# A change to a kernel

A Trainium2 kernel in Tile for eight cores. Each change is traced through the code before it is run; then its result is given, and at the end why.

## The inputs

From the reference program:

~~~python
kernel_name = 'mk_conv_preact_d2_conv_nhwc768_r2_94e408'
~~~

The reference program's inputs, by name, type and shape, before any split over the cores:

~~~text
x: bfloat16 [4, 32, 32, 384]
L0_conv_in_proj_w: bfloat16 [384, 384]
L0_conv_conv_w: bfloat16 [192, 1, 3, 3]
L0_conv_conv_b: bfloat16 [192]
L0_conv_x_proj_w: bfloat16 [4, 56, 192]
L0_conv_dt_projs_w: bfloat16 [4, 192, 24]
L0_conv_dt_projs_b: bfloat16 [4, 192]
L0_conv_A_logs: bfloat16 [768, 16]
L0_conv_Ds: bfloat16 [768]
L0_conv_out_norm_g: bfloat16 [192]
L0_conv_out_norm_b: bfloat16 [192]
L0_conv_out_proj_w: bfloat16 [384, 192]
L1_conv_w_qkv: bfloat16 [384, 1152]
L1_conv_b_qkv: bfloat16 [1152]
L1_conv_w_proj: bfloat16 [384, 384]
L1_conv_b_proj: bfloat16 [384]
L1_conv_rel_pos_h: bfloat16 [95, 32]
L1_conv_rel_pos_w: bfloat16 [95, 32]
~~~

## The kernel

This version passes the check below. Parts that the changes do not touch are left out, as marked.

~~~python
import ml_dtypes
import numpy as np
import concourse.bass as bass
import concourse.tile as tile
from concourse import mybir
from concourse.libnrt import PhysicalAddress, logical_to_physical_core_id
from concourse.replica_groups import get_dma_mask_from_physical
F32 = mybir.dt.float32
BF = mybir.dt.bfloat16
AF = mybir.ActivationFunctionType
ALU = mybir.AluOpType
AX = mybir.AxisListType
PSUM = bass.MemoryType.PSUM
GROUPS = [list(range(8))]
def input_shard_spec():
    return {
        "x": (("core_a", "core_b"), None, None, None),
        "L0_conv_dt_projs_w": (None, "hbm", None),
        "L0_conv_dt_projs_b": (None, "hbm"),
    }
def _np_consts():
    bf = ml_dtypes.bfloat16
# ... lines 23 to 59 left out
def kernel(tc, ins, outs):
    nc = tc.nc
    out = outs[0]
    V, S, G, T, Y = nc.vector, nc.scalar, nc.gpsimd, nc.tensor, nc.sync
# ... lines 64 to 68 left out
    with ExitStack() as es:
        P = es.enter_context(tc.tile_pool(name="pers", bufs=1))
        W = es.enter_context(tc.tile_pool(name="work", bufs=2))
        esC = ExitStack()
        C = esC.enter_context(tc.tile_pool(name="scanp", bufs=1))
        esA = ExitStack()
        A = esA.enter_context(tc.tile_pool(name="pa", bufs=1))
        PS = es.enter_context(tc.tile_pool(name="ps", bufs=1, space=PSUM))
        bigs = {}
        def big_pool(name, bufs):
            if "es" in bigs:
                bigs["es"].close()
            bigs["es"] = ExitStack()
            bigs["pool"] = bigs["es"].enter_context(tc.tile_pool(name=name, bufs=1, space=PSUM, reuse_waits="tile"))
            bigs["bufs"] = bufs
        big_pool("ps_a", 2)
        es.callback(lambda: bigs["es"].close())
        def big(name):
            return bigs["pool"].tile([128, 1024], F32, name=name, tag="big", bufs=bigs["bufs"])
        def small(name):
            return PS.tile([128, 512], F32, name=name, tag="small", bufs=3)
        def opst(name):
            return PS.tile([128, 512], F32, name=name, tag="ops", bufs=1)
        def mm(o, l, r, start=True, stop=True):
            return T.matmul(o, l, r, start=start, stop=stop)
        xtok = A.tile([128, 8, 384], BF, name="xtok")
# ... lines 95 to 97 left out
        ident = P.tile([128, 128], BF, name="ident")
        S.dma_start(out=ident[:], in_=consts["ident"][:])
        grp = P.tile([128, 3, 32], F32, name="grp")
        S.dma_start(out=grp[:], in_=consts["grp"][:])
        grpt = P.tile([32, 384], F32, name="grpt")
        S.dma_start(out=grpt[:], in_=consts["grpt"][:])
        w1 = A.tile([96, 2, 2, 384], BF, name="w1")
        wi = ins["L0_conv_in_proj_w"].rearrange("(g h p) c -> h p g c", g=2, h=2)
        cw = A.tile([96, 2, 9], BF, name="cw")
        cwv = ins["L0_conv_conv_w"].rearrange("d a y x -> d (a y x)")
        vecs = P.tile([96, 3, 2], BF, name="vecs")
        xpw = A.tile([112, 2, 2, 96], BF, name="xpw")
        xpv = ins["L0_conv_x_proj_w"].rearrange("k c d -> (k c) d").rearrange("(q m) d -> m q d", q=2)
        xpd = A.tile([24, 2, 4, 96], BF, name="xpd")
        wo = C.tile([128, 3, 2, 96], BF, name="wo")
        wov = ins["L0_conv_out_proj_w"].rearrange("(i p) d -> p i d", p=128)
        hs = ((0, half), (1, other))
        def vec_load(q, nm):
            for s, hv in hs:
                Y.dma_start(out=vecs[:, q, s:s + 1], in_=ins[nm].rearrange("(d o) -> d o", o=1)[bass.ds(hv * 96, 96), :])
        for s, hv in hs:
            Y.dma_start(out=w1[:, s, :, :], in_=wi[bass.ds(hv, 1), :, :, :])
        for s, hv in hs:
            Y.dma_start(out=cw[:, s, :], in_=cwv[bass.ds(hv * 96, 96), :])
        dtw = A.tile([96, 4, 24], BF, name="dtw")
        Y.dma_start(out=dtw[:], in_=ins["L0_conv_dt_projs_w"].rearrange("k d r -> d k r"))
        for s, hv in hs:
            Y.dma_start(out=xpd[:, s, :, :], in_=ins["L0_conv_x_proj_w"].rearrange("k c d -> c k d")[0:24, :, bass.ds(hv * 96, 96)])
        for s, hv in hs:
            Y.dma_start(out=xpw[:, :, s, :], in_=xpv[:, :, bass.ds(hv * 96, 96)])
        vec_load(0, "L0_conv_conv_b")
        dtb = A.tile([96, 4], BF, name="dtb")
        Y.dma_start(out=dtb[:], in_=ins["L0_conv_dt_projs_b"].rearrange("k d -> d k"))
        alog = A.tile([12, 4, 128], BF, name="alog")
        av = ins["L0_conv_A_logs"].rearrange("r n -> (r n)").rearrange("(k h j p) -> h j k p", k=4, h=2, j=12)
        Y.dma_start(out=alog[:], in_=av[bass.ds(half, 1), :, :, :])
        dsk = A.tile([96, 4], BF, name="dsk")
        dsv = ins["L0_conv_Ds"].rearrange("(k d) -> d k", k=4)
        Y.dma_start(out=dsk[:], in_=dsv[bass.ds(half * 96, 96), :])
        for s, hv in hs:
            Y.dma_start(out=wo[:, :, s, :], in_=wov[:, :, bass.ds(hv * 96, 96)])
        sel = P.tile([128, 184], BF, name="sel")
        S.dma_start(out=sel[:], in_=consts["sel"][:])
        mhalf = P.tile([128, 8], F32, name="mhalf")
        G.memset(mhalf[:], -0.5)
        pad = A.tile([96, 2, 34, 34], BF, name="pad")
        G.memset(pad[:], 0.0)
        def group_stats(bs, fill=None, work=()):
            mv = W.tile([128, 3, 2], F32, name="mv")
            for i in range(3):
                V.bn_aggr(mv[:, i, :], bs[:, i, :, :])
            m2 = W.tile([128, 3, 1], F32, name="m2")
            V.tensor_tensor(m2[:], mv[:, :, 0:1], mv[:, :, 0:1], ALU.mult)
            V.tensor_tensor(mv[:, :, 1:2], mv[:, :, 1:2], m2[:], ALU.add)
            gp = opst("gp")
            for i in range(3):
                mm(gp[0:32, 0:2], grp[:, i, :], mv[:, i, :], start=(i == 0), stop=(i == 2))
            for f in work:
                f()
            if fill is not None:
                warm(3, fill)
            gs = W.tile([32, 4], F32, name="gs")
            V.tensor_copy(gs[:, 0:2], gp[0:32, 0:2])
            V.tensor_tensor(gs[:, 2:3], gs[:, 0:1], gs[:, 0:1], ALU.mult)
            V.scalar_tensor_tensor(gs[:, 3:4], gs[:, 1:2], 1e-5, gs[:, 2:3], ALU.add, ALU.subtract)
            G.tensor_tensor(gs[:, 1:2], gs[:, 3:4], mhalf[0:32, 0:1], ALU.pow)
            V.scalar_tensor_tensor(gs[:, 2:3], gs[:, 0:1], -1.0, gs[:, 1:2], ALU.mult, ALU.mult)
            gb = opst("gb")
            for i in range(3):
                mm(gb[:, 2 * i:2 * i + 2], grpt[:, i * 128:(i + 1) * 128], gs[:, 1:3])
            if fill is not None:
                warm(2, fill)
            rs = W.tile([128, 3, 2], F32, name="rs")
            V.tensor_copy(rs[:], gb[:, 0:6].rearrange("p (a b) -> p a b", a=3))
            return rs
        xT = P.tile([128, 3, 1024], BF, name="xT")
        bs0 = W.tile([128, 3, 2, 6], F32, name="bs")
        for n in range(2):
            for c in range(3):
                pt = small("xps")
                for i in range(4):
                    mm(pt[:, i * 128:(i + 1) * 128], xtok[:, 4 * n + i, c * 128:(c + 1) * 128], ident[:])
                V.bn_stats(bs0[:, c, n, :], pt[:])
                S.copy(xT[:, c, n * 512:(n + 1) * 512], pt[:])
        H2 = (slice(0, 512), slice(512, 1024))
        xn = A.tile([128, 3, 1024], BF, name="xn")
        def warm(n, src):
            for _ in range(n):
                pt = small("warm")
                mm(pt[:], ident[:], src)
        w1T = A.tile([128, 3, 2, 2, 96], BF, name="w1T")
        dg = A.tile([96, 2, 9, 96], BF, name="dg")
        dtT = A.tile([24, 4, 96], BF, name="dtT")
        MT = A.tile([96, 2, 4, 96], BF, name="MT")
        xpB = C.tile([96, 2, 4, 8, 16], BF, name="xpB")
        xpC = C.tile([96, 2, 4, 8, 16], BF, name="xpC")
        Acol = C.tile([128, 48], F32, name="Acol")
        dsum = A.tile([96, 1], F32, name="dsum")
        dsd = C.tile([96, 96], BF, name="dsd")
        cwf = A.tile([96, 9], F32, name="cwf")
        perm = P.tile([128, 128], BF, name="perm")
        woT = P.tile([96, 2, 384], BF, name="woT")
        def tr_w1(c):
            pt = small("w1t")
            for g in range(4):
                mm(pt[:, g * 96:(g + 1) * 96], w1[:, g // 2, g % 2, c * 128:(c + 1) * 128], ident[0:96, 0:96])
            S.copy(w1T[:, c, :, :, :], pt[:, 0:384].rearrange("p (a b c) -> p a b c", a=2, b=2))
        def diag(s):
            G.tensor_tensor(dg[:, s, :, :], ident[0:96, 0:96].unsqueeze(1).broadcast_to([96, 9, 96]),
                            cw[:, s, :].unsqueeze(2).broadcast_to([96, 9, 96]), ALU.mult)
        def tr_dt():
            pt = small("dtt")
            for k in range(4):
                mm(pt[0:24, k * 96:(k + 1) * 96], dtw[:, k, :], ident[0:96, 0:96])
            S.copy(dtT[:], pt[0:24, 0:384].rearrange("p (k d) -> p k d", k=4))
        def tr_mt(s):
            pt = small("mt")
            for k in range(4):
                mm(pt[0:96, k * 96:(k + 1) * 96], xpd[:, s, k, :], dtT[:, k, :])
            S.copy(MT[:, s, :, :], pt[0:96, 0:384].rearrange("p (k d) -> p k d", k=4))
        def tr_bc(s):
            pt = small("xpt")
            for q in range(2):
                mm(pt[0:96, q * 112:(q + 1) * 112], xpw[:, q, s, :], ident[0:112, 0:112])
            pv = pt[0:96, 0:224].rearrange("p (k c) -> p k c", k=4)
            S.copy(xpB[:, s, :, :, :], pv[:, :, 24:40].unsqueeze(2).broadcast_to([96, 4, 8, 16]))
            S.copy(xpC[:, s, :, :, :], pv[:, :, 40:56].unsqueeze(2).broadcast_to([96, 4, 8, 16]))
        def tr_a():
            pt = small("alt")
            for k in range(4):
                mm(pt[:, 12 * k:12 * k + 12], alog[:, k, :], ident[0:12, 0:12])
            V.tensor_scalar(Acol[:], pt[:, 0:48], 80.0, None, ALU.min)
        xc = C.tile([96, 2, 1024], BF, name="xc")
        xcc = C.tile([96, 2, 1024], BF, name="xcc")
        gsz = P.tile([96, 2, 1024], BF, name="gsz")
        bsz = P.tile([96, 2, 1024], BF, name="bsz")
        delta = C.tile([96, 4, 1024], BF, name="delta")
        du = C.tile([96, 4, 1024], BF, name="du")
        Br, Cr = {}, {}
        def in_proj(s, g, n):
            pt = small(f"ip{g}")
            for c in range(3):
                mm(pt[0:96, :], w1T[:, c, s, g, :], xn[:, c, H2[n]], start=(c == 0), stop=(c == 2))
            return pt
        def bc_rep(k, which, p, eng):
            src = xc if k % 2 == 0 else xcc
            wt, store = ((xpB, Br), (xpC, Cr))[which]
            if p == 0 and k % 2 == 0:
                store[k // 2] = C.tile([128, 2, 2, 512], BF, name="BC"[which] + "r", bufs=2)
            pt = (small if k < 2 else opst)(f"bc{k}")
            for s in range(2):
                mm(pt[:], wt[:, s, k, :, :].rearrange("p a b -> p (a b)"), src[:, s, p::2], start=(s == 0), stop=(s == 1))
            if eng is S:
                S.copy(store[k // 2][:, k % 2, p, :], pt[:])
            else:
                V.tensor_copy(store[k // 2][:, k % 2, p, :], pt[:])
        E = mybir.EngineType
        with tc.manual_schedule(engines={E.Activation, E.DVE, E.PE, E.Pool}):
# ... lines 256 to 275 left out
            acc = A.tile([96, 16, 32], F32, name="acc")
# ... lines 277 to 283 left out
            def xcc_copy(s):
                V.tensor_copy(xcc[:, s, :].rearrange("p (w h) -> p w h", w=32), xc[:, s, :].rearrange("p (h w) -> p w h", w=32))
# ... lines 286 to 299 left out
            def dt_proj(k):
                src = xc if k % 2 == 0 else xcc
                pt = big(f"dt{k}")
                for p in range(2):
                    for s in range(2):
                        mm(pt[0:96, H2[p]], MT[:, s, k, :], src[:, s, p::2], start=(s == 0), stop=(s == 1))
                S.activation(delta[:, k, :], pt[0:96, :], AF.Softplus, bias=dtb[:, k:k + 1])
            def du_mul(k):
                src = xc if k % 2 == 0 else xcc
                (V if k < 1 else G).tensor_tensor(du[:, k, :].rearrange("p (t m) -> p t m", t=2), delta[:, k, :].rearrange("p (t m) -> p t m", t=2),
                                                   src[:, 0, :].rearrange("p (m t) -> p t m", t=2), ALU.mult)
# ... lines 311 to 332 left out
        wq = P.tile([128, 3, 1152], BF, name="wq")
        bq = P.tile([128, 2, 6], BF, name="bq")
        wp = P.tile([128, 3, 384], BF, name="wp")
        ropeq = P.tile([128, 2, 512], BF, name="ropeq")
        ropek = P.tile([128, 2, 1024], BF, name="ropek")
        kext = P.tile([128, 12, 1024], BF, name="kext")
        relp = P.tile([64, 2, 4, 32], BF, name="relp")
        bvc = P.tile([128, 3], BF, name="bvc")
        bpr = P.tile([1, 384], BF, name="bpr")
        qext = P.tile([128, 12, 512], BF, name="qext")
        wqs = P.tile([128, 3, 2, 128], BF, name="wqs")
        cen = P.tile([96, 2, 96], BF, name="cen")
        def const_loads():
            D = Y.dma_start
# ... lines 347 to 380 left out
        one1 = P.tile([1, 128], BF, name="one1")
        G.memset(one1[:], 1.0)
        onec = P.tile([96, 1], BF, name="onec")
        G.memset(onec[:], 1.0)
        bpv = P.tile([1, 384], BF, name="bpv")
        rt = P.tile([128, 128], BF, name="rt")
# ... lines 387 to 405 left out
        def wqs_work():
            for i in range(3):
                wv = wq[:, i, 0:768].rearrange("p (b c m t) -> p b c m t", b=2, c=3, t=2)
                ws = wqs[:, i, :, :].rearrange("p b (m t) -> p b m t", t=2)
                for t in range(2):
                    S.copy(ws[:, :, :, t], wv[:, :, 0, :, 1 - t])
                yield
        def gate_work():
            for s in range(2):
                S.activation(gsz[:, s, :], gsz[:, s, :], AF.Silu)
            for s in range(2):
                S.activation(bsz[:, s, :], gsz[:, s, :], AF.Identity, scale=gcol[:, 2 + s:3 + s])
                S.activation(gsz[:, s, :], gsz[:, s, :], AF.Identity, scale=gcol[:, s:s + 1])
        gcol = C.tile([96, 4], F32, name="gcol")
        spread = C.tile([96, 1536], BF, name="spread")
        Y.dma_start(out=spread[:], in_=consts["spread"][:])
        hb = [C.tile([128, 2, 514], BF, name=f"hb{i}") for i in range(3)]
# ... lines 423 to 425 left out
        one16 = C.tile([16, 96], BF, name="one16")
        G.memset(one16[:], 1.0)
        yy = P.tile([96, 2, 512], BF, name="yy")
        scr = P.tile([1, 1], F32, name="scr")
        big_pool("ps_b", 1)
        yps = [bigs["pool"].tile([128, 512], F32, name=f"yps{p}") for p in range(2)]
        for p in range(2):
            mm(yps[p][0:96, :], dsd[:], xc[:, 0, p::2], start=True, stop=False)
        def y_acc(k, p, lhs, rhs, stop=False):
            if k % 2 == 0:
                mm(yps[p][0:96, :], lhs, rhs, start=False, stop=stop)
                return
            rv = rhs.rearrange("p (a b h) -> p b h a", a=16, b=2)
            yv = [t_[0:96, :].rearrange("p (h q a) -> p q h a", h=16, q=2) for t_ in yps]
            for b in range(2):
                mm(yv[b][:, p, :, :], lhs, rv[:, b, :, :], start=False, stop=stop)
        esA.close()
        esW = ExitStack()
        WA = esW.enter_context(tc.tile_pool(name="wa", bufs=2, reuse_waits="tile"))
        side, wside, loads = side_work(), wqs_work(), const_loads()
        E = mybir.EngineType
        NB = 24
        st = {}
        def where(b):
            dr, j = b // 12, b % 12
            F, L = (0, 1) if dr == 0 else (1, 0)
            return dr, j, F, L
        def load(b, part=None):
            dr, j, F, L = where(b)
            if part == 1:
                r = slice(8 * j, 8 * j + 8)
                Y.dma_start(out=st[b]["dur"][:], in_=du[r, 2 * dr:2 * dr + 2, :].unsqueeze(1).broadcast_to([8, 16, 2, 1024]))
                return
            dtr = WA.tile([128, 2, 1024], BF, name="dtr", bufs=2)
            dur = WA.tile([128, 2, 1024], BF, name="dur", bufs=2)
            r = slice(8 * j, 8 * j + 8)
            for t_, src in ((dtr, delta), (dur, du))[:1 if part == 0 else 2]:
                Y.dma_start(out=t_[:], in_=src[r, 2 * dr:2 * dr + 2, :].unsqueeze(1).broadcast_to([8, 16, 2, 1024]))
            st[b] = dict(dtr=dtr, dur=dur)
        def decay(b):
            dr, j, F, L = where(b)
            d = st[b]
            ds = big("dsum")
            for t in range(2):
                for p in range(2):
                    mm(ds[:, H2[t]], spread[:, 128 * j:128 * j + 128], delta[:, 2 * dr + t, H2[p]], start=(p == 0), stop=(p == 1))
            a = WA.tile([128, 2, 2, 512], BF, name="a", bufs=3)
            ap = WA.tile([128, 2, 512], F32, name="ap", bufs=3)
            for t in range(2):
                c = 12 * (2 * dr + t) + j
                S.activation(a[:, t, :, :].rearrange("p a b -> p (a b)"), d["dtr"][:, t, :], AF.Exp, scale=Acol[:, c:c + 1])
            for t in range(2):
                c = 12 * (2 * dr + t) + j
                S.activation(ap[:, t, :], ds[:, H2[t]], AF.Exp, scale=Acol[:, c:c + 1])
            d.update(a=a, ap=ap)
        def inject(b):
            dr, j, F, L = where(b)
            d = st[b]
            db = WA.tile([128, 2, 2, 512], BF, name="db", bufs=3)
            dv = d["dur"][:].rearrange("p t (a m) -> p t a m", a=2)
            for t in range(2):
                (V if b == 0 or (b == 1 and t == 0) else G).tensor_tensor(db[:, t, :, :], dv[:, t, :, :], Br[dr][:, t, :, :], ALU.mult)
            d.update(db=db)
        def fold(b):
            dr, j, F, L = where(b)
            d = st[b]
            t1 = WA.tile([128, 2, 512], BF, name="t1", bufs=2)
            V.tensor_tensor(t1[:], d["a"][:, :, L, :], d["db"][:, :, F, :], ALU.mult)
            bps = []
            for t in range(2):
                bp = small("bp")
                mm(bp[:], ident[:], t1[:, t, :], start=True, stop=False)
                mm(bp[:], ident[:], d["db"][:, t, L, :], start=False, stop=True)
                bps.append(bp)
            d["bp"] = bps
        def cross(b):
            dr, j, F, L = where(b)
            d = st[b]
            cfa = WA.tile([128, 2, 512], BF, name="cfa", bufs=2)
            V.tensor_tensor(cfa[:], d["a"][:, :, F, :], Cr[dr][:, :, F, :], ALU.mult)
            d["cfa"] = cfa
        def scan(b):
            dr, j, F, L = where(b)
            d = st[b]
            h = hb[b % 3]
            for t in range(2):
                o, x0, x1_ = h[:, t, 1:513], d["ap"][:, t, :], d["bp"][t][:]
                if dr == 0:
                    V.tensor_tensor_scan(o, x0, x1_, 0.0, ALU.mult, ALU.add)
                else:
                    V.tensor_tensor_scan(o[:, ::-1], x0[:, ::-1], x1_[:, ::-1], 0.0, ALU.mult, ALU.add)
        def emit_y(b):
            dr, j, F, L = where(b)
            d = st.pop(b)
            h = hb[b % 3]
            pv_ = slice(0, 512) if dr == 0 else slice(2, 514)
            g1 = WA.tile([128, 2, 512], BF, name="g1", bufs=2)
            g2 = WA.tile([128, 2, 512], BF, name="g2", bufs=2)
            V.tensor_tensor(g1[:], h[:, :, 1:513], Cr[dr][:, :, L, :], ALU.mult)
            V.tensor_tensor(g2[:], d["cfa"][:], h[:, :, pv_], ALU.mult)
            w = sel[:, 88 - 8 * j:184 - 8 * j]
            end = b == NB - 1
            for t, q, gg in ((1, L, g1), (1, F, g2), (0, L, g1), (0, F, g2)) if end else ((1, L, g1), (0, L, g1), (1, F, g2), (0, F, g2)):
                y_acc(2 * dr + t, q, w, gg[:, t, :], stop=end and t == 0)
                if end and t == 0:
                    (S.copy if q == L else V.tensor_copy)(yy[:, q, :], yps[q][0:96, :])
            if end:
                S.activation(scr[:], mhalf[0:1, 0:1], AF.Exp)
        dct = {}
        def direct_a(k):
            F = k // 2
            cb = WA.tile([16, 512], BF, name="cb", bufs=1)
            V.tensor_tensor(cb[:], Br[k // 2][0:16, k % 2, F, :], Cr[k // 2][0:16, k % 2, F, :], ALU.mult)
            dct[k] = opst("cb_ps")
            mm(dct[k][0:96, :], one16[:], cb[:])
        def direct_b(k):
            F = k // 2
            tm = WA.tile([96, 512], BF, name="tm", bufs=1)
            V.tensor_tensor(tm[:], dct[k][0:96, :], du[:, k, H2[F]], ALU.mult)
            y_acc(k, F, ident[0:96, 0:96], tm[:])
        with tc.manual_schedule(engines={E.Activation, E.DVE, E.PE, E.SP, E.Pool}):
# ... lines 547 to 558 left out
            inject(1)
            for b in range(NB):
                if b >= 1:
                    for _ in range(2):
                        next(loads, None)
                if b + 3 < NB:
                    load(b + 3)
                if b + 2 < NB:
                    inject(b + 2)
                if b == 1:
                    for s in range(2):
                        G.tensor_scalar(gcol[:, s:s + 1], vecs[:, 1, s:s + 1], 1.0 / 192, None, ALU.mult)
                        G.tensor_copy(gcol[:, 2 + s:3 + s], vecs[:, 2, s:s + 1])
                scan(b)
                if b + 1 < NB:
                    fold(b + 1)
                    cross(b + 1)
                if b + 2 < NB:
                    decay(b + 2)
                emit_y(b)
                if b < 8:
                    bc_rep(2 + b // 2 % 2, b // 4, b % 2, S)
                elif b < 12 or 14 <= b < 18:
                    i = b - 8 if b < 12 else b - 10
                    (direct_b if i % 2 else direct_a)(i // 2)
                else:
                    next(side, None)
                if b in (14, 15, 16):
                    next(wside)
                if b == NB - 2:
                    gate_work()
            for _ in side:
# ... lines 591 to 596 left out
        B = es.enter_context(tc.tile_pool(name="pb", bufs=1, reuse_waits="tile"))
        WB = es.enter_context(tc.tile_pool(name="wb", bufs=2, reuse_waits="tile"))
        vext = B.tile([128, 8, 12, 33], BF, name="vext")
        G.memset(vext[:, :, :, 32:33], 1.0)
        yo = B.tile([96, 2, 512], BF, name="yo")
# ... lines 602 to 606 left out
                mask = get_dma_mask_from_physical(arm.pa.phys, d)
                cc.remote_dma(yo[:], yy[:], remote_sem=cc.sems[0], pid=pa.pnc, routing_id=pa.rid, dma_engine_mask=mask)
                cc.wait_inc(cc.sems[0], bin(mask).count("1"), acquire=[yo[:]])
        man = tc.manual_schedule(engines={E.Activation, E.DVE, E.PE, E.Pool, E.SP})
        man.__enter__()
        bdh = B.tile([128, 16, 4, 32], BF, name="bdh")
        bdw = B.tile([128, 32, 4, 32], BF, name="bdw")
        V.memset(bdh[:], 0.0)
        V.memset(bdw[:], 0.0)
        for hh in range(4):
            r = slice(32 * hh, 32 * hh + 32)
            for dst, n, o, blk in ((bdh, 16, 31, (hh + 1) % 4), (bdw, 32, 64 + 31, (hh + 2) % 4)):
                b = rt[r, o:o + 1]
                V.tensor_copy(dst[r, :, blk, :], bass.AP(b.tensor, b.offset, [b.ap[0], [1, n], [-1, 32]]))
        x1 = B.tile([128, 3, 1024], BF, name="x1")
        x1q = B.tile([128, 3, 512], BF, name="x1q")
        bs1 = W.tile([128, 3, 2, 6], F32, name="bs")
        yg = B.tile([96, 2, 1024], BF, name="yg")
        yc = B.tile([96, 2, 1024], BF, name="yc")
        sq = B.tile([96, 2, 1024], BF, name="sq")
        def tok(t_, n):
            return t_[:, :, n * 256:(n + 1) * 256].rearrange("c p m -> c m p")
        ycp = [big(f"yc{n}") for n in range(2)]
        for n in range(2):
            for s in range(2):
                mm(ycp[n][0:96, H2[s]], cen[:, s, :], tok(yy, n), start=True, stop=False)
        warm(2, xT[:, 2, H2[1]])
        for n in range(2):
            for s in range(2):
                mm(ycp[n][0:96, H2[s]], cen[:, 1 - s, :], tok(yo, n), start=False, stop=True)
        vp = opst("vp")
        rp = None
        rstb = []
        xps_ = {}
        def x1_base(n, i):
            xps_[n, i] = (x1b[:, H2[i]] if i < 2 else opst("x1o")[:]) if n else small("x1p")[:]
            mm(xps_[n, i], ident[:], xT[:, i, H2[n]], start=True, stop=False)
            for s in range(2):
                mm(xps_[n, i], woT[:, s, i * 128:(i + 1) * 128], bsz[:, s, H2[n]], start=False, stop=False)
        def x1_gate(n, i):
            for s in range(2):
                mm(xps_[n, i], woT[:, s, i * 128:(i + 1) * 128], yg[:, s, H2[n]], start=False, stop=(s == 1))
        def x1_evac(n, i):
            S.copy(x1[:, i, H2[n]], xps_[n, i])
        for n in range(2):
            for s in range(2):
                S.activation(sq[:, s, H2[n]], ycp[n][0:96, H2[s]], AF.Square, scale=1.0 / 192)
            for s in range(2):
                V.tensor_tensor(yc[:, s, H2[n]], ycp[n][0:96, H2[s]], gsz[:, s, H2[n]], ALU.mult)
            if n == 0:
                x1_base(0, 0)
            for i in range(4):
                for s in range(2):
                    c0 = n * 512 + i * 128
                    mm(vp[:, 4 * n + i:4 * n + i + 1], sq[:, s, c0:c0 + 128], onec[:], start=(s == 0), stop=(s == 1))
            rstd = W.tile([128, 4], F32, name="rstd")
            V.tensor_scalar(rstd[:], vp[:, 4 * n:4 * n + 4], 1.0 / 192, 1e-5, ALU.mult, ALU.add)
            rb = W.tile([128, 4], BF, name="rstb")
            G.tensor_tensor(rb[:], rstd[:], mhalf[:, 0:4], ALU.pow)
            rstb.append(rb)
            if n == 0:
                x1_base(0, 1)
        x1_base(0, 2)
        rp = big("rp")
        for n in range(2):
            for i in range(4):
                mm(rp[0:96, n * 512 + i * 128:n * 512 + (i + 1) * 128], rstb[n][:, i:i + 1].broadcast_to([128, 96]), ident[:])
            if n == 0:
                x1b = big("x1b")
                x1_base(1, 0)
                x1_base(1, 1)
            for s in range(2):
                V.tensor_tensor(yg[:, s, H2[n]], yc[:, s, H2[n]], rp[0:96, H2[n]], ALU.mult)
        x1_base(1, 2)
        for n in range(2):
            for i in range(3):
                x1_gate(n, i)
        for n in range(2):
            for i in range(3):
                V.bn_stats(bs1[:, i, n, :], xps_[n, i])
                if n == 0:
                    x1_evac(n, i)
        for i in range(3):
            x1_evac(1, i)
        warm(4, xT[:, 2, H2[1]])
        rs1 = group_stats(bs1, xT[:, 2, H2[1]])
        x2 = B.tile([128, 3, 1024], BF, name="x2")
        x2q = B.tile([128, 3, 512], BF, name="x2q")
        for i in range(3):
            V.tensor_scalar(x2q[:, i, :], x1[:, i, bass.ds(half * 512, 512)], rs1[:, i, 0:1], rs1[:, i, 1:2], ALU.mult, ALU.add)
        for i in range(3):
            V.tensor_scalar(x2[:, i, H2[0]], x1[:, i, H2[0]], rs1[:, i, 0:1], rs1[:, i, 1:2], ALU.mult, ALU.add)
            S.activation(x2[:, i, H2[1]], x1[:, i, H2[1]], AF.Identity, scale=rs1[:, i, 0:1], bias=rs1[:, i, 1:2])
        G.tensor_copy(x1q[:], x1[:, :, bass.ds(half * 512, 512)])
        def qkv_group(g):
            def proj(a, w, x):
                pt = small("qk")
                for i in range(3):
                    mm(pt[:], w[:, i, :], x[:, i, :], start=(i == 0), stop=(i == 2))
                return pt
            def rope(n, w, b, x, tab, first):
                o = WB.tile([128, n], BF, name=f"m{n}0"), WB.tile([128, n], BF, name=f"m{n}1")
                for c0 in range(0, n, 512):
                    r = slice(c0, c0 + 512)
                    p0 = proj(0, wq[:, :, w:w + 128], x[:, :, r])
                    if g == 0:
                        V.scalar_tensor_tensor(o[0][:, r], p0[:], bq[:, 0, b:b + 1], tab[:, 0, r], ALU.add, ALU.mult)
                        p1 = proj(0, wqs[:, :, b // 3, :], x[:, :, r])
                        V.scalar_tensor_tensor(o[1][:, r], p1[:], bq[:, 1, b:b + 1], tab[:, 1, r], ALU.add, ALU.mult)
                        yield o
                    else:
                        e = WB.tile([128, 512], BF, name="raw")
                        S.activation(e[:], p0[:], AF.Identity, bias=bq[:, 0, b:b + 1])
                        yield o
                        p1 = small("qks")
                        mm(p1[:], perm[:], e[:])
                        V.tensor_tensor(o[0][:, r], e[:], tab[:, 0, r], ALU.mult)
                        V.tensor_tensor(o[1][:, r], p1[:], tab[:, 1, r], ALU.mult)
                        yield o
            for qm in rope(512, g * 128, g, x2q, ropeq, True):
                yield
            qst = WB.tile([128, 3, 512], BF, name="qst")
            V.tensor_tensor(qst[:, 0, :], qm[0][:], qm[1][:], ALU.add)
            for hh in range(4):
                r = slice(32 * hh, 32 * hh + 32)
                if g == 0:
                    G.tensor_copy(qext[r, hh, :], qst[r, 0, :])
                else:
                    G.dma_start(out=qext[r, 4 * g + hh, :], in_=qst[r, 0, :])
            yield
            def rel_send(part, hs_):
                for hh in hs_:
                    r = slice(32 * hh, 32 * hh + 32)
                    Y.dma_start(out=qext[r, 4 * g + (hh - part) % 4, :], in_=qst[r, part, :])
            def rel_h():
                rh = (small if g else opst)("rh")
                for h in range(16):
                    mm(rh[:, h * 32:(h + 1) * 32], bdh[:, h, :, :].rearrange("p a b -> p (a b)"), qst[:, 0, h * 32:(h + 1) * 32])
                if g:
                    S.copy(qst[:, 1, :], rh[:])
                return rh
            def rel_w(rh):
                rw = small("rw")
                qv = qst[:, 0, :].rearrange("p (h w) -> p w h", w=32)
                for w in range(32):
                    mm(rw[:, w * 16:(w + 1) * 16], bdw[:, w, :, :].rearrange("p a b -> p (a b)"), qv[:, w, :])
                rv = rw[:, 0:512].rearrange("p (w h) -> p w h", h=16)
                if g:
                    S.copy(qst[:, 2, :].rearrange("p (h w) -> p w h", w=32), rv)
                    return
                for hh in range(4):
                    r = slice(32 * ((hh + 1) % 4), 32 * ((hh + 1) % 4) + 32)
                    S.copy(qext[r, hh, :], rh[r, 0:512])
                    r = slice(32 * ((hh + 2) % 4), 32 * ((hh + 2) % 4) + 32)
                    S.copy(qext[r, hh, :].rearrange("p (h w) -> p w h", w=32), rv[r])
            for t, km in enumerate(rope(1024, 384 + g * 128, 3 + g, x2, ropek, False)):
                if g == 0 and t == 1:
                    rel_w(rel_h())
                elif g and t == 0:
                    rh = rel_h()
                elif g and t == 1:
# ... lines 768 to 782 left out
        def v_work():
            for tk in range(8):
                pt = small("vps")
                for i in range(3):
                    mm(pt[:, 0:384], x2[:, i, tk * 128:(tk + 1) * 128], wq[:, i, 768:1152], start=(i == 0), stop=(i == 2))
                S.copy(vext[:, tk, :, 0:32], pt[:, 0:384].rearrange("p (h d) -> p h d", h=12))
                yield
        for _ in qkv_group(0):
            pass
        vw = v_work()
        CH = [(0, 2), (2, 1), (3, 1)]
# ... lines 794 to 797 left out
        NS = len(steps)
        every = [B.tile([128, 8, n, 384], BF, name=f"every{c}") for c, (_, n) in enumerate(CH)]
        fin = [B.tile([128, n, 384], BF, name=f"fin{c}") for c, (_, n) in enumerate(CH)]
        osu = B.tile([128, 4, 12, 33], F32, name="osu")
        oTs = B.tile([128, 3, 4, 128], BF, name="oTs")
        prs = {}
        def row_max(s, i):
            hd, qt = steps[s][i]
            pt = big("sqk")
            for u in range(2):
                mm(pt[:, u * 512:(u + 1) * 512], qext[:, hd, qt * 128:(qt + 1) * 128], kext[:, hd, u * 512:(u + 1) * 512])
            mx = WB.tile([128, 1], BF, name="mx", bufs=6)
            V.tensor_reduce(mx[:], pt[:], AX.X, ALU.max, negate=True)
            mr = 32 * ((hd + 3) % 4)
            Y.dma_start(out=qext[mr:mr + 1, hd, qt * 128:(qt + 1) * 128], in_=mx[:])
        def expo(s, j):
            (h0, q0), (h1, q1) = steps[s]
            if j == 0:
                prs[s] = WB.tile([128, 8, 256], BF, name="pr", bufs=3)
            pt = small("sps")
            for u in range(2):
                kt = slice((2 * j + u) * 128, (2 * j + u + 1) * 128)
                if h0 == h1:
                    mm(pt[:, u * 256:(u + 1) * 256], kext[:, h0, kt], qext[:, h0, q0 * 128:q0 * 128 + 256])
                else:
                    for v, (hd, qt) in enumerate(steps[s]):
                        mm(pt[:, u * 256 + v * 128:u * 256 + v * 128 + 128], kext[:, hd, kt], qext[:, hd, qt * 128:qt * 128 + 128])
            S.activation(prs[s][:, 2 * j:2 * j + 2, :], pt[:].rearrange("p (a b) -> p a b", a=2), AF.Exp)
        ops_t = {}
        def pv(s, i):
            (h0, q0), (h1, q1) = steps[s]
            if i == 0:
                ops_t[s] = opst("ops")
            hd = steps[s][i][0]
            for kt in range(8):
                mm(ops_t[s][:, i * 33:(i + 1) * 33], prs[s][:, kt, i * 128:(i + 1) * 128], vext[:, kt, hd, :], start=(kt == 0), stop=(kt == 7))
            if i == 1:
                S.copy(osu[:, q0:q1 + 1, h0:h1 + 1, :].rearrange("p q h d -> p (q h) d") if h0 != h1 else osu[:, q0:q1 + 1, h0, :],
                       ops_t[s][:, 0:66].rearrange("p (a b) -> p a b", a=2))
        ov = out.rearrange("b h w c -> (b h w) c").rearrange("(r a p) c -> p r a c", r=8, p=128)
        def norm(q0, n, g, fast=False):
            hs_ = slice(4 * g, 4 * g + 4)
            rc = WB.tile([128, n, 4, 1], F32, name="rc")
            V.reciprocal(rc[:], osu[:, q0:q0 + n, hs_, 32:33])
            if not fast:
                yield
            osb = WB.tile([128, n, 128], BF, name="osb")
            V.tensor_tensor(osb[:].rearrange("p a (h d) -> p a h d", h=4), osu[:, q0:q0 + n, hs_, 0:32], rc[:].broadcast_to([128, n, 4, 32]), ALU.mult)
            yield
            if not fast:
                yield
            pt = small("oT")
            for a in range(n):
                mm(pt[:, a * 128:(a + 1) * 128], osb[:, a, :], ident[:])
            (V.tensor_copy if fast else S.copy)(oTs[:, g, q0:q0 + n, :].rearrange("p a b -> p (a b)"), pt[:, 0:n * 128])
            yield
        fps = {}
        def proj_base(qt):
            fps[qt] = small("fp")
            mm(fps[qt][:, 0:384], one1[:], bpv[:], start=True, stop=False)
            for i in range(3):
                mm(fps[qt][:, i * 128:(i + 1) * 128], x1q[:, i, qt * 128:(qt + 1) * 128], ident[:], start=False, stop=False)
            for g in range(2):
                mm(fps[qt][:, 0:384], oTs[:, g, qt, :], wp[:, g, :], start=False, stop=False)
        def proj_end(c, a):
            qt = CH[c][0] + a
            mm(fps[qt][:, 0:384], oTs[:, 2, qt, :], wp[:, 2, :], start=False, stop=True)
            S.copy(fin[c][:, a, :], fps[qt][:, 0:384])
        def send(c):
            with tc.collective(replica_groups=GROUPS, shared_outs=[every[c][:]], sems=1, stream=f"gather{c}") as cc:
                for arm in tc.SwitchCoreId([mybir.EngineType.Pool], n=128):
                    l = arm.logical
                    r = l % 8
                    phys = [logical_to_physical_core_id(l - r + i, arm.node_id_4, trn_type="TRN2") for i in range(8)]
                    if r:
                        pa = PhysicalAddress.from_phys(phys[0])
                        mask = get_dma_mask_from_physical(arm.pa.phys, phys[0])
                        cc.remote_dma(every[c][:, r, :, :], fin[c][:], remote_sem=cc.sems[0], pid=pa.pnc, routing_id=pa.rid, dma_engine_mask=mask)
                    else:
                        cc.wait_entry_barrier(synchronizes=[every[c][:]])
                        n = sum(bin(get_dma_mask_from_physical(phys[i], phys[0])).count("1") for i in range(1, 8))
                        cc.wait_inc(cc.sems[0], n, acquire=[every[c][:]])
        def write(c):
            a0, n = CH[c]
            last = c == len(CH) - 1
            Y.dma_start(out=ov[:, 0, a0:a0 + n, :], in_=fin[c][:])
            for a in range(n):
                for i, (r0, r1) in enumerate(((1, 5), (5, 8))):
                    (S if last and i else Y).dma_start(out=ov[:, r0:r1, a0 + a, :], in_=every[c][:, r0:r1, a, :])
        def finish(c):
            q0, n = CH[c]
            yield from norm(q0, n, 2, c > 0)
            for a in range(n):
                proj_base(q0 + a)
                proj_end(c, a)
                yield
            send(c)
            yield
            if c:
                write(c)
        def chain(*gens):
            for g_ in gens:
                yield from g_
        sched = {0: lambda: qkv_group(1), 4: lambda: qkv_group(2), 8: lambda: chain(norm(0, 2, 0), norm(2, 2, 0)),
                 13: lambda: norm(0, 2, 1), 17: lambda: finish(0), 21: lambda: norm(2, 2, 1), 23: lambda: finish(1)}
        side = vw
        for s in range(-2, NS):
            if s in sched:
                for _ in side:
                    pass
                side = sched[s]()
            if s in (8, 9, 10):
                G.memset(every[s - 8][:, 1:8, :, :], 0.0)
            if s == NS - 2:
                write(0)
            for i in range(2):
                if s + 2 < NS:
                    row_max(s + 2, i)
                if 0 <= s:
                    expo(s, 2 * i)
                    expo(s, 2 * i + 1)
                if s >= 1:
                    pv(s - 1, i)
                next(side, None)
                if s < 0:
                    next(side, None)
        for _ in side:
            pass
        proj_base(3)
        for i in range(2):
            pv(NS - 1, i)
        for _ in norm(3, 1, 2, True):
            pass
        proj_end(2, 0)
        man.__exit__(None, None, None)
        send(2)
        write(2)
~~~

## The check

Each version is built for the chip and then run in the instruction-level simulator with its race detector on. The run must end, and the outputs must be finite and agree with the reference within bounds. A version can fail by a data race, a semaphore race, a deadlock, NaN or inf, wrong values, a read of memory that it has not written, or a refusal by the build. The simulator fills memory that was never written with NaN and refuses most reads of bytes that still belong to an earlier tile. Tile gives a tile its slot at its first write; tiles of one tag take their slots in the order in which the code first writes them, while other ready work may be reordered; a deadlock over slots is found when the kernel is built. The race detector takes semaphore waits and drains, with what follows from them, as order. Queue order serves between TensorE's matmuls and transposes, except in the row-tile case below; on another engine it does not order a compute instruction's write after an earlier compute instruction's read, whatever the distance. It also counts as data races, when nothing orders them, two engines on one PSUM bank and 32-partition quadrant, reads included; two matmuls from different row tiles of one tiling mode into one bank and quadrant; and two Pool instructions in which different Q7 cores both read or both write the same 16 partitions, the cores being counted from each operand's start partition. A wait on an engine's compute instruction covers its earlier compute instructions. Most reads of SBUF or PSUM bytes last written under another tensor's name are refused, padding included.

## Change 1, to the kernel above

~~~diff
--- before.py
+++ after.py
@@ -142,7 +142,7 @@
         G.memset(mhalf[:], -0.5)
         pad = A.tile([96, 2, 34, 34], BF, name="pad")
         G.memset(pad[:], 0.0)
-        def group_stats(bs, fill=None, work=()):
+        def group_stats(bs, fill=None, work=(), work2=(), work3=()):
             mv = W.tile([128, 3, 2], F32, name="mv")
             for i in range(3):
                 V.bn_aggr(mv[:, i, :], bs[:, i, :, :])
@@ -161,10 +161,16 @@
             V.tensor_tensor(gs[:, 2:3], gs[:, 0:1], gs[:, 0:1], ALU.mult)
             V.scalar_tensor_tensor(gs[:, 3:4], gs[:, 1:2], 1e-5, gs[:, 2:3], ALU.add, ALU.subtract)
             G.tensor_tensor(gs[:, 1:2], gs[:, 3:4], mhalf[0:32, 0:1], ALU.pow)
+            for f in work2:
+                f()
+            if fill is not None:
+                warm(3, fill)
             V.scalar_tensor_tensor(gs[:, 2:3], gs[:, 0:1], -1.0, gs[:, 1:2], ALU.mult, ALU.mult)
             gb = opst("gb")
             for i in range(3):
                 mm(gb[:, 2 * i:2 * i + 2], grpt[:, i * 128:(i + 1) * 128], gs[:, 1:3])
+            for f in work3:
+                f()
             if fill is not None:
                 warm(2, fill)
             rs = W.tile([128, 3, 2], F32, name="rs")
@@ -502,7 +508,11 @@
             dr, j, F, L = where(b)
             d = st[b]
             cfa = WA.tile([128, 2, 512], BF, name="cfa", bufs=2)
-            V.tensor_tensor(cfa[:], d["a"][:, :, F, :], Cr[dr][:, :, F, :], ALU.mult)
+            if b % 3 == 2 and b < NB - 2:
+                for t, e in ((0, V), (1, G)):
+                    e.tensor_tensor(cfa[:, t, :], d["a"][:, t, F, :], Cr[dr][:, t, F, :], ALU.mult)
+            else:
+                V.tensor_tensor(cfa[:], d["a"][:, :, F, :], Cr[dr][:, :, F, :], ALU.mult)
             d["cfa"] = cfa
         def scan(b):
             dr, j, F, L = where(b)
@@ -613,11 +623,12 @@
         bdw = B.tile([128, 32, 4, 32], BF, name="bdw")
         V.memset(bdh[:], 0.0)
         V.memset(bdw[:], 0.0)
-        for hh in range(4):
+        def rel_diag(hh, which):
             r = slice(32 * hh, 32 * hh + 32)
-            for dst, n, o, blk in ((bdh, 16, 31, (hh + 1) % 4), (bdw, 32, 64 + 31, (hh + 2) % 4)):
-                b = rt[r, o:o + 1]
-                V.tensor_copy(dst[r, :, blk, :], bass.AP(b.tensor, b.offset, [b.ap[0], [1, n], [-1, 32]]))
+            dst, n, o, blk = ((bdh, 16, 31, (hh + 1) % 4), (bdw, 32, 64 + 31, (hh + 2) % 4))[which]
+            b = rt[r, o:o + 1]
+            V.tensor_copy(dst[r, :, blk, :], bass.AP(b.tensor, b.offset, [b.ap[0], [1, n], [-1, 32]]))
+        rel_jobs = [lambda hh=hh, w=w: rel_diag(hh, w) for hh in range(4) for w in range(2)]
         x1 = B.tile([128, 3, 1024], BF, name="x1")
         x1q = B.tile([128, 3, 512], BF, name="x1q")
         bs1 = W.tile([128, 3, 2, 6], F32, name="bs")
@@ -651,10 +662,6 @@
         for n in range(2):
             for s in range(2):
                 S.activation(sq[:, s, H2[n]], ycp[n][0:96, H2[s]], AF.Square, scale=1.0 / 192)
-            for s in range(2):
-                V.tensor_tensor(yc[:, s, H2[n]], ycp[n][0:96, H2[s]], gsz[:, s, H2[n]], ALU.mult)
-            if n == 0:
-                x1_base(0, 0)
             for i in range(4):
                 for s in range(2):
                     c0 = n * 512 + i * 128
@@ -664,8 +671,11 @@
             rb = W.tile([128, 4], BF, name="rstb")
             G.tensor_tensor(rb[:], rstd[:], mhalf[:, 0:4], ALU.pow)
             rstb.append(rb)
+            for s in range(2):
+                V.tensor_tensor(yc[:, s, H2[n]], ycp[n][0:96, H2[s]], gsz[:, s, H2[n]], ALU.mult)
             if n == 0:
-                x1_base(0, 1)
+                x1_base(0, 0)
+        x1_base(0, 1)
         x1_base(0, 2)
         rp = big("rp")
         for n in range(2):
@@ -689,7 +699,7 @@
         for i in range(3):
             x1_evac(1, i)
         warm(4, xT[:, 2, H2[1]])
-        rs1 = group_stats(bs1, xT[:, 2, H2[1]])
+        rs1 = group_stats(bs1, xT[:, 2, H2[1]], rel_jobs[:3], rel_jobs[3:5], rel_jobs[5:])
         x2 = B.tile([128, 3, 1024], BF, name="x2")
         x2q = B.tile([128, 3, 512], BF, name="x2q")
         for i in range(3):
@@ -853,16 +863,20 @@
             yield
         fps = {}
         def proj_base(qt):
-            fps[qt] = small("fp")
+            fps[qt] = (small if qt < 2 else big)("fp")
             mm(fps[qt][:, 0:384], one1[:], bpv[:], start=True, stop=False)
             for i in range(3):
                 mm(fps[qt][:, i * 128:(i + 1) * 128], x1q[:, i, qt * 128:(qt + 1) * 128], ident[:], start=False, stop=False)
             for g in range(2):
                 mm(fps[qt][:, 0:384], oTs[:, g, qt, :], wp[:, g, :], start=False, stop=False)
+        def bases():
+            for qt in (2, 3):
+                proj_base(qt)
+                yield
         def proj_end(c, a):
             qt = CH[c][0] + a
             mm(fps[qt][:, 0:384], oTs[:, 2, qt, :], wp[:, 2, :], start=False, stop=True)
-            S.copy(fin[c][:, a, :], fps[qt][:, 0:384])
+            (V.tensor_copy if c == 1 else S.copy)(fin[c][:, a, :], fps[qt][:, 0:384])
         def send(c):
             with tc.collective(replica_groups=GROUPS, shared_outs=[every[c][:]], sems=1, stream=f"gather{c}") as cc:
                 for arm in tc.SwitchCoreId([mybir.EngineType.Pool], n=128):
@@ -884,22 +898,22 @@
             for a in range(n):
                 for i, (r0, r1) in enumerate(((1, 5), (5, 8))):
                     (S if last and i else Y).dma_start(out=ov[:, r0:r1, a0 + a, :], in_=every[c][:, r0:r1, a, :])
-        def finish(c):
-            q0, n = CH[c]
-            yield from norm(q0, n, 2, c > 0)
-            for a in range(n):
-                proj_base(q0 + a)
-                proj_end(c, a)
-                yield
-            send(c)
-            yield
-            if c:
-                write(c)
+        def finish():
+            yield from norm(0, 2, 2)
+            for a in range(2):
+                proj_base(a)
+                yield
+                proj_end(0, a)
+            send(0)
+        def hold(n, g_):
+            for _ in range(n):
+                yield
+            yield from g_
         def chain(*gens):
             for g_ in gens:
                 yield from g_
         sched = {0: lambda: qkv_group(1), 4: lambda: qkv_group(2), 8: lambda: chain(norm(0, 2, 0), norm(2, 2, 0)),
-                 13: lambda: norm(0, 2, 1), 17: lambda: finish(0), 21: lambda: norm(2, 2, 1), 23: lambda: finish(1)}
+                 13: lambda: norm(0, 2, 1), 16: lambda: hold(1, finish()), 20: lambda: chain(norm(2, 2, 1, True), bases()), 23: lambda: norm(2, 1, 2, True)}
         side = vw
         for s in range(-2, NS):
             if s in sched:
@@ -923,12 +937,14 @@
                     next(side, None)
         for _ in side:
             pass
-        proj_base(3)
+        proj_end(1, 0)
         for i in range(2):
             pv(NS - 1, i)
+        send(1)
         for _ in norm(3, 1, 2, True):
             pass
         proj_end(2, 0)
         man.__exit__(None, None, None)
         send(2)
+        write(1)
         write(2)
~~~

### Trace

1. The hunks in order.
 a. `group_stats` gains `work2`, `work3` and a second `warm(3, fill)`: DVE copies, and PSUM tag `small`.
 b. `cross` splits `cfa` between V and G when `b % 3 == 2 and b < NB - 2`: tag `cfa`, 2 slots.
 c. The `rt` to `bdh`/`bdw` copies become `rel_jobs`, run from the second `group_stats`.
 d. `yc` multiplies move after `rstd`/`rb`; `x1_base(0, 0)` and `(0, 1)` move later: `big`, `small` and `ops` banks.
 e. `group_stats(bs1, ...)` receives `rel_jobs[:3]`, `[3:5]`, `[5:]`.
 f. `proj_base` uses `big` for qt 2 and 3; `bases()` is new; `proj_end` copies on V for c == 1.
 g. `finish`, `hold` and `sched` are rewritten (16, 20 and 23 replace 17, 21 and 23): reads of `osu`, writes of `oTs` and `fin`.
 h. The tail gains `proj_end(1, 0)`, `send(1)` and a late `write(1)`.

2. Hunks a, c, e. Are all eight diagonal copies made before `rel_h` reads? The list is hh 0..3 times w 0..1, eight entries; the slices take 3, 2 and 3. Lambdas bind `hh=hh, w=w`. The zero memsets on V are issued first; the regions overlap, so Tile orders them with semaphores. `qkv_group(0)` is called after `group_stats`, so the copies precede the readers in code. The extra `warm` tiles have no reader, so each `small` slot is released after its matmul. The default empty tuples leave the other call unchanged. This closes.

3. Hunk b. Trips: b = 2 (called at loop b = 1), b = 11, b = 20 take the split; b = 23 does not. The G operand is SBUF bf16 on 128 partitions from partition 0, so each Q7 core stays on its own partitions; no PSUM is touched. `cfa` for b = 2 reuses the slot of b = 0, last read by V in `emit_y(0)`. The G half is a second writer of that slot, and nothing in `inject` on G orders it after `emit_y(0)`; it depends on Tile's release wait reaching both writers. Tile tracks accesses and generates the semaphores, so no fault follows from the printed lines. As to a cycle: G waits for `a[b+1]`, produced by S one trip earlier, and V waits for G's half of `cfa` only in `emit_y(b+1)`. No cycle.

4. Hunk d. V now runs rstd0, yc0, rstd1, yc1. PE runs vp0, `x1_base(0,0)`, vp1, `x1_base(0,1)`, `x1_base(0,2)`, `rp`. `rp` takes a `big` slot after `ycp[0]` is read by S (`sq`) and V (`yc` n = 0), both needing only earlier PE work. `x1b` likewise waits for `ycp[1]`. The three `x1p` tiles fill `small` exactly, and no other `small` tile comes before `x1_evac(0, i)`. `vp` is last read by rstd1, before `x1_base(1, 2)` asks for `ops`. Two engines on the `vp` bank are serialised by Tile. This closes.

5. Hunk f, slots of `big`. The last `row_max` runs at s = 21. With `norm(2,2,1,True)` taking two nexts at s = 20, `bases` starts at s = 21, i = 0: after `row_max(23,0)`, `proj_base(2)` takes one slot and holds it. At i = 1 `row_max(23,1)` uses the other, then `proj_base(3)` wants one. With two slots given from the free pool, the slot of `row_max(23,1)` comes free after its V reduce and DMA-independent release. The pool's reopening with its buffer count is left out (lines 591 to 596), but `ycp` holds two `big` tiles live, so at least two exist. No cycle is shown.

6. Hunk g, `finish` at 16. `hold(1, ...)` uses up i = 0 of s = 16; at i = 1 `pv(15, 1)` with its `S.copy(osu...)` precedes the reciprocal. Steps to 15 are thus copied. Then osb at s = 17 i = 0, `oT` at s = 18 i = 0, `proj_base(0)` at s = 18 i = 1, `proj_end(0,0)` and `proj_base(1)` at s = 19 i = 0, `proj_end(0,1)` and `send(0)` at s = 19 i = 1. `fp` holds one `small` slot across two `expo` tiles, and three exist. `write(0)` at s = 22 follows. This part closes.

7. Hunk g, the entry at 20. The list `steps` is left out (lines 794 to 797), so which steps hold group 1 with qt 2 and 3 must be bounded from the passing schedule. Twelve heads times four qt are 48 pairs, two per step, hence 24 steps. The old `finish(0)` at s = 17, i = 0 began with a reciprocal over qt 0, 1 of group 2 after only `pv(16, 0)`, so steps 0..15 contain those. The old `norm(0,2,1)` and `norm(0,2,0)` come earlier still, so all of qt 0, 1 (24 pairs) is in 0..15. The second norm of the chain at 8 begins at s = 10, so group 0 with qt 2, 3 (8 pairs) is also there. That makes 32 pairs, filling the sixteen steps 0..15 completely. Group 1 with qt 2, 3 is 8 pairs, four whole steps, all from step 16 on; the old read at s = 21, i = 0 needs them by step 19. They are therefore exactly 16, 17, 18 and 19.

8. When does the new norm read them? At s = 20, i = 0 the order is `row_max(22, 0)`, two `expo`, `pv(19, 0)`, `next(side, None)`. `chain` enters `norm(2, 2, 1, True)`, where `if not fast: yield` is skipped: `V.reciprocal(rc[:], osu[:, q0:q0 + n, hs_, 32:33])` and the `osb` multiply are both issued in this first next. The copy of step 19 to `osu` stands under `if i == 1` in `pv`, so it is issued later, at s = 20, i = 1. Is there any other writer of `osu`? It has no memset; the only printed writer is that copy. Step 19's head in qt 2, 3 is read before it is written.

9. Could Tile or scheduling reorder the read after the copy? Tile derives dependencies from program order, so the later S copy becomes a write after the read, held behind it. The manual schedule covers DVE and Activation. So the read occurs first on every schedule. `osu` is one tile of pool `pb`, opened after earlier pools closed, so its unwritten bytes hold another tile's data or NaN.

10. Rest of hunk g and h. `norm(2,1,2,True)` at 23 reads after `pv(22, 0)`; qt 2 of group 2 was in place for the old `finish(1)` at the same s, so it closes. `proj_end(1, 0)` follows the drained side; `fin[1]` is written by V, then sent, and `write(1)` follows `send(1)`.

11. Weighing. Steps 2 to 6 and 10 give no certain fault; the second `cfa` writer and the `big` slots are only possible ones. Step 8 is certain: `osu` of step 19 is read one half-trip before its copy, because the entry at 20 has no `hold(1, ...)` like the entry at 16. The forecast is a refused read of unwritten or foreign bytes.

Verdict before the run: it reads memory that it has not written, or goes out of bounds (chance of passing: 5 in 100).

### Result

The version read memory that it had not written, or went out of bounds.

~~~text
concourse.bass_interp.WorkerFailure: Worker process crashed during simulation: 1 (exit code 1), 2 (exit code 1), 3 (exit code 1), 4 (exit code 1), 5 (exit code 1), 6 (exit code 1), 7 (exit code 1), 8 (exit code 1)
Worker 1 raised RuntimeError: Attempt to read data for sbuf tensor osu_2204 (id: 332) accessed memory that's potentially conflicting with
- ap_1494 (line 479, id: 276)
- a_1539 (line 478, id: 284)
~~~

## Trying a fix

Step 8 of the trace found this. The refused read of `osu_2204` (id 332) is that reciprocal's; `ap_1494` (line 479, id 276) and `a_1539` (line 478, id 284) are `decay` tiles whose bytes the unwritten part of `osu` still holds. The entry at 20 needs one `hold`.

~~~diff
--- before.py
+++ after.py
@@ -914,5 +914,5 @@
                 yield from g_
         sched = {0: lambda: qkv_group(1), 4: lambda: qkv_group(2), 8: lambda: chain(norm(0, 2, 0), norm(2, 2, 0)),
-                 13: lambda: norm(0, 2, 1), 16: lambda: hold(1, finish()), 20: lambda: chain(norm(2, 2, 1, True), bases()), 23: lambda: norm(2, 1, 2, True)}
+                 13: lambda: norm(0, 2, 1), 16: lambda: hold(1, finish()), 20: lambda: hold(1, chain(norm(2, 2, 1, True), bases())), 23: lambda: norm(2, 1, 2, True)}
         side = vw
         for s in range(-2, NS):
~~~

The reciprocal now follows `pv(19, 1)` and its copy. The `oT` work falls at s = 21, i = 0, `proj_base(2)` at i = 1 after the last `row_max`, `proj_base(3)` at s = 22, so all ends before the drain at 23. The two `fp` tiles need two `big` slots and no later `big` tile follows. What remains is a second fault hidden so far, in the late `send(1)` or `write(1)`; that looks unlikely. Chance of passing: 87 in 100.

The patched version passed the check.

The run confirms that one `hold` at entry 20 removes the refused read and that no second fault in `send(1)` or `write(1)` shows in the simulator; the patched version was not run on a chip. The patch cures the fault: the read now follows its producer. It gives up half a trip of the earlier start. By the turn count, starting the chain at 21 without `hold` would also do (not run).

## Why change 1 failed

The deciding rule comes from the check: most reads of bytes that still belong to an earlier tile are refused. Tile keeps program order between a read and a later write, so it cannot supply a copy that the code issues after the read. Before the change, entry 21 began after `pv(19, 1)` had issued its copy at s = 20, i = 1.

On a chip nothing would refuse the read: by the code, stale bytes would be normalised into `oTs` and the output (not run).

The trace in hindsight. Step 8 decided it, resting on step 7: 24 pairs of qt 0 and 1 plus 8 of group 0 fill steps 0 to 15, leaving 16 to 19 for group 1. Step 7 inferred `steps`, which is left out, from the old entries 8, 13, 17 and 21. Step 5 inferred its bound of two `big` slots from `ycp`, since the count itself is left out. Step 9's pool closing also rests on left-out lines; the message bears out that earlier tiles owned the bytes. Step 3 names only three of the seven trips that take the split: b = 5, 8, 14 and 17 take it as well. The second `cfa` writer, named as a possible fault, stands in the patched version too, and its pass closes it for the simulator only. The order on the `big` slots differs there, because `hold(1, ...)` also moves `proj_base(2)` behind `row_max(23, 1)`; but the failing version reached the simulator, so its build had found no deadlock over slots.

To carry over. When a generator is moved to an earlier schedule entry or made to skip yields, find the half-trip of its first read and compare it with the half-trip in which the last producer, here a copy under `if i == 1`, is issued.
